# A change to a kernel

A Trainium2 kernel in raw Bass. Each change is traced through the code before it is run; then its result is given, and at the end why.

## The inputs

From the reference program:

~~~python
kernel_name = 'mk_gnn_ffn_d2_gnn_r8_f6a076'
~~~

The reference program's inputs, by name, type and shape:

~~~text
x: float32 [1250, 512]
src: int32 [40000]
dst: int32 [40000]
L0_gnn_Ws: float32 [8, 512, 64]
L0_gnn_Wb: float32 [8, 64]
L0_gnn_a_w: float32 [8, 128]
L0_gnn_a_b: float32 [8]
L0_ffn_Wg: float32 [512, 16]
L0_ffn_bg: float32 [16]
L0_ffn_We: float32 [16, 512, 512]
L0_ffn_be: float32 [16, 512]
L1_gnn_W: float32 [512, 512]
L1_gnn_b: float32 [512]
L1_ffn_Wr: float32 [512, 8]
L1_ffn_br: float32 [8]
L1_ffn_W1: float32 [8, 512, 512]
L1_ffn_b1: float32 [8, 512]
L1_ffn_W2: float32 [8, 512, 512]
L1_ffn_b2: float32 [8, 512]
~~~

## The kernel

This version passes the check below. Parts that the changes do not touch are left out, as marked.

~~~python
import math
import numpy as np
import concourse.bass as bass
from concourse import mybir
from contextlib import ExitStack
F32 = mybir.dt.float32
F16 = mybir.dt.float16
I32 = mybir.dt.int32
ALU = mybir.AluOpType
ACT = mybir.ActivationFunctionType
AX = mybir.AxisListType
P = 128
NODES, D = 1250, 512
T = (NODES + P - 1) // P
NP = T * P
LAST = NODES - (T - 1) * P
K = D // P
EDGES = 40000
CH = 3
GE = CH * P
NG = (EDGES + GE - 1) // GE
GLAST = EDGES - (NG - 1) * GE
WN = 16
NW = NP // WN
RW = WN * T
NPAIR = NG + NW - 1
LB = 8
# ... lines 28 to 34 stand in the diff
S1 = 208
SPILL = E1 * S1
NO = (NODES - S1 + P - 1) // P
ROW = D + 3 + E1
FAR = 4096
WS = 256.0
RZ = 4
BY_ACT = (1, 3, 4, 5, 7, 9)
STEEP = 1e30
RX = 4
# ... lines 45 to 51 stand in the diff
                   Wr_d, br_d, W1_d, b1_d, W2_d, b2_d, out_d):
    ctx = ExitStack()
    with ctx:
        def sb(name, shape, dt=F32):
            return ctx.enter_context(nc.sbuf_tensor(name, shape, dt))
        sems = {}
        def sem(name):
            if name not in sems:
                sems[name] = ctx.enter_context(nc.semaphore(name))
            return sems[name]
        def carve(region, at, shape, dt=F32):
            n = int(np.prod(shape))
            words = n if dt in (F32, I32) else (n + 1) // 2
            v = region[:, at:at + words]
            if dt != F32:
                v = v.bitcast(dt)
            if len(shape) > 1:
                names = " ".join(f"a{i}" for i in range(len(shape)))
                v = v.rearrange(f"p ({names}) -> p {names}", **{f"a{i}": s for i, s in enumerate(shape)})
            return v, at + words
        row = sb("row", [P, T, ROW])
        x = row[:, :, 0:D]
        ident = sb("ident", [P, P])
        ident16 = sb("ident16", [P, P], F16)
        tri = sb("tri", [P, P])
        ones = sb("ones", [P, P])
        zero16 = sb("zero16", [P, 400], F16)
        xh_ring = sb("xh_ring", [P, 2, D])
        xT_ring = sb("xT_ring", [P, 2, K, P])
# ... lines 81 to 100 left out
        C, o = carve(mid, 0, [T, NP], F16)
        gWT, o = carve(mid, o, [K, D])
        free0 = o
        hp, o = carve(mid, o, [T, 2, D], F16)
# ... lines 105 to 107 left out
        z0, o = carve(mid, o, [NP], F16)
        big = sb("big", [P, E1 * K * D])
        src_i, o = carve(big, 0, [GE], I32)
        dst_i, o = carve(big, o, [GE], I32)
        lo_i, o = carve(big, o, [GE], I32)
        hi_i, o = carve(big, o, [GE], I32)
        w_i, o = carve(big, o, [GE], I32)
        lo_f, o = carve(big, o, [GE])
        q_f, o = carve(big, o, [GE])
        iota_lo, o = carve(big, o, [P], F16)
# ... lines 118 to 124 stand in the diff
        from_, o = carve(big, o, [NPAIR])
        inside, o = carve(big, o, [NPAIR])
        tv, o = carve(big, o, [NPAIR])
        wneg, o = carve(big, o, [NPAIR])
        wk, o = carve(big, o, [NPAIR], I32)
        W0, o = carve(big, o, [K, H, F])
        VP, o = carve(big, 0, [T, 2, H, 2, FE], F16)
        nacc, o = carve(big, o, [T, H, FE])
        z1, o = carve(big, o, [NP], F16)
        unit = 2 * K * D
        W32 = [carve(big, i * unit, [2, K, D])[0] for i in range(3)] + \
              [carve(mid, unit // 2 + i * unit, [2, K, D])[0] for i in range(3)]
        W16 = [[carve(big, 3 * unit + l * K * D, [2, K, D], F16)[0] for l in range(2)],
               [carve(mid, 0, [2, K, D], F16)[0], carve(mid, unit // 2 + 3 * unit, [2, K, D], F16)[0]]]
        aux = sb("aux", [P, T * D])
        thr_bc, _ = carve(aux, 0, [2, NP])
        x2T, _ = carve(aux, 0, [T, K, P])
        xs, o = carve(aux, 0, [RX, 2, ROW])
        ids, o = carve(aux, o, [RX, 2], I32)
        Wb_bc, o = carve(aux, 2 * NP, [H, F])
# ... lines 145 to 147 left out
        raw1, o = carve(aux, 2 * NP, [T, 2, FE])
        junk, o = carve(aux, o, [NP], F16)
        work = sb("work", [P, 2 * T * FE + RZ * NP // 2])
        vtmp, o = carve(work, 0, [2, T, FE])
        cz, o = carve(work, o, [RZ, NP], F16)
        xT16, o = carve(work, 0, [2, 2, K, S1], F16)
# ... lines 154 to 156 left out
        W0T, _ = carve(work, 0, [2, D])
        thrT, _ = carve(work, 0, [NP])
        hs, o = carve(work, 0, [2, D])
        rtmp, o = carve(work, o, [2, D])
        gW, _ = carve(work, 1812, [K, D])
        zero, _ = carve(work, NP, [1, ROW])
        raw = [raw0, raw1]
        zmask = [z0, z1]
        at = 0
        Wa, at = carve(small, at, [K, 2 * H])
        cb, at = carve(small, at, [2 * H])
        ab_bc, at = carve(small, at, [H])
        sc, at = carve(small, at, [T, 2 * H])
        atb, at = carve(small, at, [T, H])
        thr, at = carve(small, at, [T, H])
        asmax, at = carve(small, at, [H])
        cs, at = carve(small, at, [H])
        zz, at = carve(small, at, [T, H])
        ll, at = carve(small, at, [T, H])
        e1t, at = carve(small, at, [T, H])
        e2t, at = carve(small, at, [T, H])
        d1t, at = carve(small, at, [T, H])
        A1, at = carve(small, at, [T, H])
        A2, at = carve(small, at, [T, H])
        B1, at = carve(small, at, [T, H])
        B2, at = carve(small, at, [T, H])
        steep, at = carve(small, at, [T, H])
        grp, at = carve(small, at, [8])
        kt, at = carve(small, at, [MAXPASS])
        npass, at = carve(small, at, [1], I32)
        rden, at = carve(small, at, [H])
        msum, at = carve(small, at, [T, K])
        mean, at = carve(small, at, [K])
        gt, at = carve(small, at, [4, E0])
        gs, at = carve(small, at, [8])
        gidx, at = carve(small, at, [1], I32)
        at = 0
        lg, at = carve(small, at, [T, E1])
        mx10, at = carve(small, at, [T])
        em, at = carve(small, at, [T])
        oh, at = carve(small, at, [T, E1])
        osum, at = carve(small, at, [T, E1])
        eq, at = carve(small, at, [T, E1])
        rank, at = carve(small, at, [T])
        first, at = carve(small, at, [T])
        over, at = carve(small, at, [T])
        pos, at = carve(small, at, [T], I32)
        cmp_, at = carve(small, at, [E1, NO])
        tl, at = carve(small, at, [E1])
        cum, at = carve(small, at, [E1])
        base, at = carve(small, at, [E1])
        tcmp, at = carve(small, at, [NO, E1 - 1])
        te_f, at = carve(small, at, [NO])
        te, at = carve(small, at, [NO], I32)
        nspill, at = carve(small, at, [1], I32)
        b1o, at = carve(small, at, [K])
        gsum, at = carve(small, at, [RX, 2])
        gate, at = carve(small, at, [RX, 2])
        gate_ws, at = carve(small, at, [RX, 2])
# ... lines 216 to 218 left out
        bank = [ctx.enter_context(nc.psum_tensor(f"bank{i}", [P, 512], F32)) for i in range(8)]
        thr_d = nc.dram_tensor("thr_scratch", [H, NP], F32, kind="Internal").ap()
# ... lines 221 to 223 left out
        block = ctx.enter_context(nc.Block())
        def at_least(eng, name, value):
            if isinstance(value, int) and value <= 0:
                return
# ... lines 228 to 233 stand in the diff
        def _(sp):
            sp.wait_ge(sem("edge_pads"), 2)
            full = (NG - 1) * GE
            for i_d, i_sb in ((src_d, src_i), (dst_d, dst_i)):
                sp.dma_start(i_sb[0:NG - 1, :], i_d[0:full].rearrange("(g e) -> g e", e=GE)).then_inc(sem("ld_edges"), 16)
                sp.dma_start(i_sb[NG - 1:NG, 0:GLAST], i_d[full:EDGES].rearrange("(g e) -> g e", g=1)).then_inc(sem("ld_edges"), 16)
            for k in range(K):
                sp.dma_start(W0[:, k, :, :], Ws_d[:, k * P:(k + 1) * P, :].rearrange("h p f -> p h f")).then_inc(sem("ld_w0"), 16)
# ... lines 242 to 249 left out
            sp.dma_start(gW, gW_d.rearrange("(k p) i -> p k i", p=P)).then_inc(sem("ld_gw"), 16)
            for dst, src in ((gb_bc[:, :], gb_d.partition_broadcast(P)),
# ... lines 252 to 256 left out
                sp.dma_start(dst, src).then_inc(sem("ld_w1"), 16)
# ... lines 258 to 269 left out
            sp.dma_start(We, We_d[bass.ds(e, 1), :, :].rearrange("a (k p) o -> p (a k) o", p=P)).then_inc(sem("ld_we"), 16)
            sp.dma_start(be_bc[:, :], be_d[bass.ds(e, 1), :].rearrange("a o -> (a o)").partition_broadcast(P)).then_inc(sem("ld_we"), 16)
# ... lines 272 to 304 left out
            sp.sem_inc(sem("o_done"), 1)
            with sp.If(n > 0):
                sp.wait_ge(sem("o_scattered"), 16 * T)
                with sp.Fori(0, n) as i:
                    sp.wait_ge(sem("o_done"), i + 1)
                    sp.sem_inc(sem("sp_step"), 1)
                    e = sp.value_load(te[0:1, bass.ds(i, 1)], min_val=0, max_val=E1 - 1)
                    sp.dma_start(W32[0][:, 0, :, :], W1_d[bass.ds(e, 1), :, :].rearrange("a (k p) f -> p (a k) f", p=P)).then_inc(sem("o_ld"), 16)
                    sp.dma_start(W32[0][:, 1, :, :], W2_d[bass.ds(e, 1), :, :].rearrange("a (k p) f -> p (a k) f", p=P)).then_inc(sem("o_ld"), 16)
                    sp.dma_start(gb_bc[:, :], b2_d[bass.ds(e, 1), :].rearrange("a o -> (a o)").partition_broadcast(P)).then_inc(sem("o_ld"), 16)
                    sp.dma_start(xs[:, 0, 0, :], xp_d[bass.ds(i * P + SPILL, P), :]).then_inc(sem("o_ld"), 16)
                sp.wait_ge(sem("o_done"), n + 1)
                sp.sem_inc(sem("sp_step"), 1)
        @block.gpsimd
        def _(g):
            nc.gpsimd.memset(src_i[96:NG, :], 0).then_inc(sem("edge_pads"), 1)
            nc.gpsimd.memset(dst_i[96:NG, :], NP).then_inc(sem("edge_pads"), 1)
# ... lines 322 to 325 left out
            nc.gpsimd.memset(ident[:, :], 0.0).then_inc(sem("pc"), 1)
            g.wait_ge(sem("pc"), 2)
            nc.gpsimd.affine_select(out=tri[:, :], in_=ones[:, :], compare_op=ALU.is_gt, fill=0.0,
                                    base=0, pattern=[[1, P]], channel_multiplier=-1)
            nc.gpsimd.affine_select(out=ident[:, :], in_=ident[:, :], compare_op=ALU.not_equal, fill=1.0,
                                    base=0, pattern=[[-1, P]], channel_multiplier=1).then_inc(sem("pc"), 1)
# ... lines 332 to 334 left out
            nc.gpsimd.iota(iota_q, [[1, RW]], base=1, **kw).then_inc(sem("consts"), 1)
            nc.gpsimd.memset(C.bitcast(F32), 0.0).then_inc(sem("C_zeroed"), 1)
# ... lines 337 to 342 left out
            nc.gpsimd.affine_select(out=valid[:, :], in_=ones[:, 0:1], compare_op=ALU.is_gt, fill=0.0,
                                    base=LAST, pattern=[[0, 1]], channel_multiplier=-1)
# ... lines 345 to 348 left out
            nc.gpsimd.tensor_copy(ident16[:, :], ident[:, :]).then_inc(sem("pool_ready"), 1)
            g.wait_ge(sem("asmax"), 1)
            nc.gpsimd.partition_all_reduce(cs, asmax, P, bass.bass_isa.ReduceOp.max).then_inc(sem("cs_ready"), 1)
            g.wait_ge(sem("exps"), 1)
            g.wait_ge(sem("evacA"), T)
            def value(i):
# ... lines 355 to 357 left out
                nc.gpsimd.tensor_tensor(vtmp[:, i % 2, :, :], Wx[:, :, h, :],
                                        bc((B1, B2)[b][:, :, h], [P, T, FE]), ALU.mult).then_inc(sem("v_made"), 1)
# ... lines 360 to 364 left out
            def numer(h):
                g.wait_ge(sem("raw_made"), 4 * (h + 1))
                r = raw[h % 2]
                nc.gpsimd.tensor_tensor(r[:, :, 0, :], r[:, :, 0, :], bc(A1[:, :, h], [P, T, FE]), ALU.mult).then_inc(sem("pn"), 1)
                nc.gpsimd.tensor_tensor(r[:, :, 1, :], r[:, :, 1, :], bc(A2[:, :, h], [P, T, FE]), ALU.mult).then_inc(sem("pn"), 1)
# ... lines 370 to 383 left out
            for s in range(T):
                d = C[:, s, s * P:(s + 1) * P]
                last = nc.gpsimd.tensor_tensor(d, d, ident16[:, :], ALU.add)
            last.then_inc(sem("loops"), 1)
# ... lines 388 to 421 left out
            n = g.value_load(nspill[0:1, 0:1], min_val=0, max_val=NO)
            with g.If(n > 0):
                g.wait_ge(sem("o_pos"), 1)
                for t in range(T):
                    m = P if t < T - 1 else LAST
                    nc.gpsimd.indirect_dma_start(xp_d, bass.IndirectOffsetOnAxis(ap=pos[0:m, t:t + 1], axis=0),
                                                 row[0:m, t, :], None, bounds_check=SPILL + NO * P - 1,
                                                 oob_is_err=False).then_inc(sem("o_scattered"), 16)
                with g.Fori(0, n) as i:
                    g.wait_ge(sem("o_res"), i + 1)
                    g.sem_inc(sem("pool_step"), 1)
                    nc.gpsimd.indirect_dma_start(out_d, bass.IndirectOffsetOnAxis(ap=ids[:, 0, 0:1], axis=0),
# ... lines 434 to 436 left out
                    g.sem_inc(sem("o_done"), 1)
        @block.scalar
        def _(a):
            act = nc.scalar.activation
            def ln_sqrt(n):
                a.wait_ge(sem("ln_var"), n + 1)
                act(sd[:, n % 2:n % 2 + 1], ve[:, n % 2:n % 2 + 1], ACT.Sqrt).then_inc(sem("ln_sd"), 1)
# ... lines 444 to 455 stand in the diff
                    a.wait_ge(sem("a_zeroed"), 1)
                    flat_a = a_blk.rearrange("p b c -> p (b c)")
                    for c in range(2):
                        for h in range(2):
                            r = slice(h * F, (h + 1) * F)
                            act(flat_a[r, c * H + h::2 * H + 2], bank[5][r, 256 + c * K:256 + (c + 1) * K], ACT.Copy)
                    act(WbT, bank[5][:, 256 + 2 * K:256 + 3 * K], ACT.Copy).then_inc(sem("a_spread"), 1)
                if b < 2:
                    for k in (2 * b, 2 * b + 1):
                        a.wait_ge(sem("w0T_psum"), k + 1)
                        if k >= 2:
                            a.wait_ge(sem("w0T_used"), k - 1)
                        act(W0T[:, k % 2, :], bank[6 + k % 2][:, :], ACT.Copy).then_inc(sem("w0T_ready"), 1)
                else:
# ... lines 470 to 479 stand in the diff
                    t = BEGIN[b - 1]
# ... lines 481 to 490 stand in the diff
                        act(thrT[0:H, i * 512:i * 512 + n * P], bank[5 + i][0:H, 0:n * P], ACT.Copy).then_inc(sem("thrT_ready"), 1)
            a.wait_ge(sem("exp_in"), 1)
            act(B1, d1t, ACT.Exp)
            act(B2, d1t, ACT.Exp, scale=SLOPE)
            act(A1, e1t, ACT.Exp)
            act(A2, e2t, ACT.Exp).then_inc(sem("exps"), 1)
# ... lines 497 to 504 stand in the diff
                act(VP[:, :, 0, h, b, :], vtmp[:, i % 2, :, :], ACT.Copy).then_inc(sem("v_hi"), 1)
            def raw_copy(h):
                if h >= 2:
                    a.wait_ge(sem("nacc_made"), h - 1)
                for b in range(4):
                    n3 = min(3, T - 3 * b)
                    a.wait_ge(sem("acc_done"), h + 1)
                    act(raw[h % 2][:, 3 * b:3 * b + n3, :, :],
                        bank[4 * (h % 2) + b][:, 0:n3 * 2 * FE].rearrange("p (t b f) -> p t b f", b=2, f=FE),
                        ACT.Copy).then_inc(sem("raw_made"), 1)
# ... lines 515 to 521 left out
            a.wait_ge(sem("hist_done"), 1)
# ... lines 523 to 534 left out
            def degree(s):
                if s:
                    a.wait_ge(sem("deg_made"), s)
                act(junk, C[:, s, :], ACT.Copy, accum_out=deg[:, s:s + 1]).then_inc(sem("deg_made"), 1)
# ... lines 539 to 549 left out
            for t in range(T + 1):
# ... lines 551 to 555 left out
                if t >= 1:
                    a.wait_ge(sem("hs_made"), t)
                    act(hp[:, t - 1, 0, :], hs[:, (t - 1) % 2, :], ACT.Copy).then_inc(sem("h_hi"), 1)
            def w_hi(e, l):
# ... lines 560 to 563 left out
                if l:
                    act(w, w, ACT.Copy, scale=WS).then_inc(sem("w_scaled"), 1)
                    a.wait_ge(sem("w_scaled"), e + 1)
                act(W16[e % 2][l][:, 0, :, :], w, ACT.Copy, scale=1.0 if l else WS).then_inc(sem(f"w_hi{l}"), 1)
# ... lines 568 to 584 left out
            act(b1T[:, :, :].rearrange("p e k -> p (e k)"), bank[7][:, 0:E1 * K], ACT.Copy).then_inc(sem("b1_made"), 1)
# ... lines 586 to 592 left out
            def x_hi(e):
                if e >= 2:
                    a.wait_ge(sem("m1_done"), 2 * (e - 1))
                for q in range(2):
                    a.wait_ge(sem("xs_psum"), 2 * e + q + 1)
                    act(xT16[:, e % 2, 0, 2 * q:2 * q + 2, :], bank[q][:, 0:2 * S1].rearrange("p (k m) -> p k m", k=2),
                        ACT.Copy).then_inc(sem("x_hi"), 1)
# ... lines 600 to 625 left out
            with a.If(n > 0):
                with a.Fori(0, n) as i:
                    a.wait_ge(sem("o_ld"), 64 * i + 64)
                    a.sem_inc(sem("act_step"), 1)
                    act(xs[:, 0, 0, D + 3:ROW], xs[:, 0, 0, D + 3:ROW], ACT.Exp, accum_out=gsum[:, 0, 0:1]).then_inc(sem("o_summed"), 1)
                    a.wait_ge(sem("o_xT_psum"), i + 1)
                    a.sem_inc(sem("act_step"), 1)
                    act(xT_ring[:, 0, :, :], bank[0][:, :].rearrange("p (k m) -> p k m", k=K), ACT.Copy).then_inc(sem("o_xT"), 1)
                    a.wait_ge(sem("o_m1"), i + 1)
                    a.sem_inc(sem("act_step"), 1)
                    for f in range(K):
                        act(xT_ring[:, 1, f, :], bank[2][:, f * P:(f + 1) * P], ACT.Relu, bias=b1o[:, f:f + 1]).then_inc(sem("o_hT"), 1)
        @block.vector
        def _(v):
            V = nc.vector
            count = [0]
            def link(ins):
                count[0] += 1
                ins.then_inc(sem("dve"), 1)
                v.wait_ge(sem("dve"), count[0])
# ... lines 646 to 651 left out
            def ln_norm(n, xt, dst, keep=None):
# ... lines 653 to 658 left out
                V.tensor_scalar(dst, xt, m, r, ALU.subtract, ALU.mult).then_inc(sem("xh_made"), 1)
# ... lines 660 to 671 left out
            def evac_a(t):
                v.wait_ge(sem("linA"), t + 1)
                V.tensor_tensor(Wx[:, t, :, 0:F], bank[2 + t % 2][:, :].rearrange("p (h f) -> p h f", h=H), Wb_bc, ALU.add)
                V.tensor_tensor(sc[:, t, :], bank[4 + t % 2][:, 0:2 * H], cb, ALU.add).then_inc(sem("evacA"), 1)
            def scores():
                v.wait_ge(sem("evacA"), T)
                link(V.tensor_tensor(atb, sc[:, :, 0:H], ab_bc.unsqueeze(1).to_broadcast([P, T, H]), ALU.add))
                V.tensor_scalar(thr, atb, -1.0, None, ALU.mult).then_inc(sem("thr_made"), 1)
                V.tensor_scalar(steep, sc[:, :, H:2 * H], STEEP, None, ALU.mult)
                V.tensor_reduce(asmax, sc[:, :, H:2 * H].rearrange("p t h -> p h t"), AX.X, ALU.max).then_inc(sem("asmax"), 1)
            def exponents():
# ... lines 683 to 686 left out
                link(V.scalar_tensor_tensor(ll, zz, SLOPE, zz, ALU.mult, ALU.max))
                V.tensor_tensor(e1t, zz, ll, ALU.subtract)
                V.scalar_tensor_tensor(e2t, zz, SLOPE, ll, ALU.mult, ALU.subtract).then_inc(sem("exp_in"), 1)
# ... lines 690 to 692 left out
            link(V.tensor_scalar(kt[0:1, :], iotaK[0:1, 0:MAXPASS], float(NPAIR), None, ALU.mult))
# ... lines 694 to 696 left out
            def pair_tables(p):
# ... lines 698 to 700 left out
                V.tensor_scalar(grp[gp, 5:6], grp[gp, 5:6], -float(RW), None, ALU.mult)
                V.tensor_scalar(from_[gp, :], iotaK[gp, :], grp[gp, 3:4], None, ALU.is_ge).then_inc(sem("g2"), 1)
                v.wait_ge(sem("g2"), p + 1)
                V.scalar_tensor_tensor(inside[gp, :], iotaK[gp, :], grp[gp, 4:5], from_[gp, :], ALU.is_lt, ALU.mult)
                V.tensor_scalar(tv[gp, :], iotaK[gp, :], -float(RW), grp[gp, 5:6], ALU.mult, ALU.add).then_inc(sem("g3"), 1)
                v.wait_ge(sem("g3"), p + 1)
# ... lines 707 to 713 stand in the diff
                    V.tensor_copy(loT.rearrange("p (k j) c -> p k j c", j=CH)[:, :, j:j + n, :],
                                  bc(lo_ps[:, 0:NPAIR * n].rearrange("p (j k) -> p k j", j=n), twice(n)))
                    ins = V.tensor_scalar(qT.rearrange("p (k j) c -> p k j c", j=CH)[:, :, j:j + n, :],
                                          bc(q_ps[:, 0:NPAIR * n].rearrange("p (j k) -> p k j", j=n), twice(n)),
                                          0.0, RW + 1.0, ALU.max, ALU.min)
                ins.then_inc(sem("tables"), 1)
                v.wait_ge(sem("tables"), p + 1)
            def onehot(out, values, picked, n, width):
                shape = [P, n, width // 2, 2]
                return V.tensor_tensor(out.rearrange("p c (v two) -> p c v two", two=2),
                                       values.rearrange("p (v two) -> p v two", two=2).unsqueeze(1).to_broadcast(shape),
                                       picked.unsqueeze(2).to_broadcast(shape), ALU.is_equal)
            def onehots(base, off, slot, depth):
# ... lines 727 to 744 stand in the diff
                if b in BEGIN:
                    ln_stats(BEGIN[b], x[:, BEGIN[b], :])
                onehots(b * LB, b * LB, b % 2, 2)
                if b - 1 in BEGIN:
                    t = BEGIN[b - 1]
                    ln_norm(t, x[:, t, :], xh_ring[:, t % 2, :])
                if b - 3 in BEGIN:
# ... lines 752 to 774 stand in the diff
                for s in range(T):
                    i = h * T + s
                    if i >= RZ:
                        v.wait_ge(sem("cz_used"), i - RZ + 1)
                    if s in BY_ACT:
                        m = h * len(BY_ACT) + BY_ACT.index(s)
                        v.wait_ge(sem("z_made"), m + 1)
                        V.tensor_tensor(cz[:, i % RZ, :], zmask[m % 2], C[:, s, :], ALU.mult).then_inc(sem("cz_made"), 1)
                    else:
                        V.scalar_tensor_tensor(cz[:, i % RZ, :], thr_bc[:, h % 2, :], sc[:, s, H + h:H + h + 1],
                                               C[:, s, :], ALU.is_le, ALU.mult).then_inc(sem("cz_made"), 1)
            v.wait_ge(sem("nacc_made"), H)
            def token_sum(t):
                v.wait_ge(sem("xT_ready"), T + t + 1)
                V.tensor_reduce(msum[:, t, :], x2T[:, t, :, :], AX.X, ALU.add)
            for t in range(T):
                v.wait_ge(sem("U_done"), t + 1)
                for g2 in range(2):
                    hh = slice(4 * g2, 4 * g2 + 4)
                    ins = V.tensor_tensor(num[:, hh, :], bank[2 * (t % 2) + g2][:, 0:4 * FE].rearrange("p (h f) -> p h f", f=FE),
                                          bc(A2[:, t, hh], [P, 4, FE]), ALU.mult)
# ... lines 796 to 800 left out
                link(V.tensor_tensor(num[:, :, 0:F], num[:, :, 0:F], bc(rden, [P, H, F]), ALU.mult))
# ... lines 802 to 815 left out
            V.tensor_scalar(mean, mean, 1.0 / NODES, None, ALU.mult).then_inc(sem("mean_ready"), 1)
# ... lines 817 to 840 left out
            def message(t):
# ... lines 842 to 846 left out
                V.tensor_scalar(hs[:, t % 2, :], hs[:, t % 2, :], dis[:, t:t + 1], None, ALU.mult).then_inc(sem("hs_made"), 1)
# ... lines 848 to 852 left out
            def split_w1(e):
                v.wait_ge(sem("w_hi0"), e + 1)
                w = W16[e % 2][0]
                V.scalar_tensor_tensor(w[:, 1, :, :], W32[e % RW32][:, 0, :, :], WS, w[:, 0, :, :],
                                       ALU.mult, ALU.subtract).then_inc(sem("w_lo0"), 1)
# ... lines 858 to 938 left out
            def result(e):
                r = e % RX
                v.wait_ge(sem("b2_used"), e + 1)
                for j, m in enumerate((P, S1 - P)):
                    v.wait_ge(sem("m2_done"), 2 * e + j + 1)
                    V.scalar_tensor_tensor(xs[0:m, r, j, 0:D], bank[4 + 2 * (e % 2) + j][0:m, :], gate_ws[0:m, r, j:j + 1],
                                           xs[0:m, r, j, 0:D], ALU.mult, ALU.add).then_inc(sem("res_made"), 1)
# ... lines 946 to 966 left out
            with v.If(n > 0):
# ... lines 968 to 974 left out
                with v.Fori(0, n) as i:
                    v.wait_ge(sem("o_ld"), 64 * i + 64)
                    v.sem_inc(sem("dve_step"), 1)
# ... lines 978 to 980 left out
                    V.tensor_scalar(xh_ring[:, 0, :], xs[:, 0, 0, 0:D], xs[:, 0, 0, D:D + 1], xs[:, 0, 0, D + 1:D + 2],
                                    ALU.subtract, ALU.mult).then_inc(sem("o_normed"), 1)
                    v.wait_ge(sem("o_normed"), i + 1)
                    v.sem_inc(sem("dve_step"), 1)
                    v.wait_ge(sem("o_summed"), i + 1)
                    v.sem_inc(sem("dve_step"), 1)
                    V.reciprocal(gate[:, 0, 0:1], gsum[:, 0, 0:1]).then_inc(sem("o_gate"), 1)
                    v.wait_ge(sem("o_gate"), i + 1)
                    v.sem_inc(sem("dve_step"), 1)
                    V.scalar_tensor_tensor(xs[:, 0, 0, 0:D], gb_bc[:, :], gate[:, 0, 0:1],
                                           xs[:, 0, 0, 0:D], ALU.mult, ALU.add).then_inc(sem("o_bias"), 1)
                    v.wait_ge(sem("o_bias"), i + 1)
                    v.sem_inc(sem("dve_step"), 1)
                    v.wait_ge(sem("o_m2"), i + 1)
                    v.sem_inc(sem("dve_step"), 1)
                    V.scalar_tensor_tensor(xs[:, 0, 0, 0:D], bank[4][:, :], gate[:, 0, 0:1],
                                           xs[:, 0, 0, 0:D], ALU.mult, ALU.add).then_inc(sem("o_res"), 1)
        @block.tensor
        def _(pe):
            mm = nc.tensor.matmul
            def transposes(src, b, name):
                for k in range(K):
                    ins = nc.tensor.transpose(b[:, k * P:(k + 1) * P], src[:, k * P:(k + 1) * P], ident[:, :])
                ins.then_inc(sem(name), 1)
            def tile_T(n, src, b):
                pe.wait_ge(sem("xh_made"), n + 1)
                if n >= 2:
                    pe.wait_ge(sem("xT_ready"), n - 1)
                transposes(src, b, "xt_psum")
            def linear(lhs, rhs, out, name=None):
                for k in range(K):
                    ins = mm(out, lhs[:, k, :], rhs(k), start=k == 0, stop=k == K - 1)
                if name:
                    ins.then_inc(sem(name), 1)
            pe.wait_ge(sem("pc"), 3)
# ... lines 1016 to 1039 stand in the diff
                for i, n in enumerate((4, 4, 2)):
                    for q in range(n):
                        ins = nc.tensor.transpose(bank[5 + i][0:H, q * P:(q + 1) * P], thr[:, 4 * i + q, :], ident[:, :])
                    ins.then_inc(sem("thrT_psum"), 1)
            def pair_matmuls(p):
                pe.wait_ge(sem("picks"), p + 1)
                for j in range(CH):
                    e = slice(j * P, (j + 1) * P)
                    o = slice(j % 2 * NPAIR, (j % 2 + 1) * NPAIR)
                    lo_ps, q_ps = table_banks(j)
                    mm(lo_ps[:, o], lo_f[0:NG, e], inside[0:NG, :], start=True, stop=True)
# ... lines 1051 to 1063 stand in the diff
                    pe.wait_ge(sem("ld_a"), 16 * 3)
                    for c in range(3):
                        ins = nc.tensor.transpose(bank[5][:, 256 + c * K:256 + (c + 1) * K], a_nat[0:K, c, :, :].rearrange("b h f -> b (h f)"),
                                                  ident[0:K, 0:K])
                    ins.then_inc(sem("a_psum"), 1)
                else:
                    pe.wait_ge(sem("a_spread"), 1)
                    weights_of(2 * b - 2)
                    weights_of(2 * b - 1)
                if b < 2:
                    for k in (2 * b, 2 * b + 1):
                        transposes(W0[:, k, :, :].rearrange("p h f -> p (h f)"), bank[6 + k % 2], "w0T_psum")
                else:
                    for i in range(K):
                        ins = mm(bank[5][:, K * 2 * H:(K + 1) * 2 * H], WbT[:, i:i + 1].to_broadcast([P, P]), a_blk[:, i, :],
                                 start=i == 0, stop=i == K - 1)
                    ins.then_inc(sem("wa_psum"), 1)
            def weights_of(k):
                pe.wait_ge(sem("w0T_ready"), k + 1)
                for b in range(K):
# ... lines 1084 to 1111 stand in the diff
                if h >= 2:
                    pe.wait_ge(sem("raw_made"), 4 * (h - 1))
                for b in range(4):
                    w = min(3, T - 3 * b) * 2 * FE
                    mm(bank[4 * (h % 2) + b][:, 0:w], zero16[:, 0:P], zero16[:, 0:w], start=True, stop=False)
                pe.wait_ge(sem("v_lo"), 2 * h + 2)
                for s in range(T):
                    i = h * T + s
                    pe.wait_ge(sem("cz_made"), i + 1)
                    for t in range(T):
                        for part in range(2):
                            ins = mm(acc_region(h, t), cz[:, i % RZ, t * P:(t + 1) * P],
# ... lines 1124 to 1127 left out
                pe.sem_inc(sem("acc_done"), 1)
            def all_edges(t):
                if t >= 2:
                    pe.wait_ge(sem("U_used"), t - 1)
                for g2 in range(2):
                    for s in range(T):
                        for part in range(2):
                            ins = mm(bank[2 * (t % 2) + g2][:, 0:4 * FE].rearrange("p (h f) -> p h f", f=FE), C[:, s, t * P:(t + 1) * P],
# ... lines 1136 to 1152 left out
            mm(bank[7][:, 0:1], ones[0:1, :], gs[0:1, 4:5], start=True, stop=True).then_inc(sem("gate_bc"), 1)
            pe.wait_ge(sem("ld_we"), 32)
            def ff(t):
                pe.wait_ge(sem("xT_ready"), T + t + 1)
# ... lines 1157 to 1159 left out
            def lin_c(t):
                pe.wait_ge(sem("xT_ready"), 2 * T + t + 1)
# ... lines 1162 to 1181 left out
            def lin_d(t):
                pe.wait_ge(sem("xT_ready"), 3 * T + t + 1)
# ... lines 1184 to 1208 left out
            mm(bank[6][:, 0:E1], ones[:, :], osum[:, T - 1, :], start=True, stop=True).then_inc(sem("total_psum"), 1)
            nc.tensor.transpose(bank[7][:, 0:E1 * K], b1_nat[:, :], ident[0:E1 * K, 0:E1 * K]).then_inc(sem("b1_psum"), 1)
# ... lines 1211 to 1257 left out
            with pe.If(n > 0):
                with pe.Fori(0, n) as i:
                    pe.wait_ge(sem("o_normed"), i + 1)
                    pe.sem_inc(sem("pe_step"), 1)
# ... lines 1262 to 1265 left out
                    pe.sem_inc(sem("pe_step"), 1)
# ... lines 1267 to 1272 left out
                    pe.sem_inc(sem("pe_step"), 1)
# ... lines 1274 to 1277 left out
def kernel(**inputs):
# ... lines 1279 to 1282 left out
    for name in _INS:
        a = np.ascontiguousarray(inputs[name])
        arrays[f"in_{name}"] = a
        args.append(nc.dram_tensor(f"in_{name}", a.shape, mybir.dt.from_np(a.dtype), kind="ExternalInput").ap())
    args.append(nc.dram_tensor("out", (NODES, D), F32, kind="ExternalOutput").ap())
# ... lines 1288 to 1290 left out
~~~

## The check

Each version is built for the chip and then run in the instruction-level simulator with its race detector on. The run must end, and the outputs must be finite and agree with the reference within bounds. A version can fail by a data race, a semaphore race, a deadlock, NaN or inf, wrong values, a read of memory that it has not written, or a refusal by the build. The simulator fills memory that was never written with NaN and refuses most reads of bytes that still belong to an earlier tile. The race detector takes semaphore waits and drains, with what follows from them, as order. Queue order serves between TensorE's matmuls and transposes, except in the row-tile case below; on another engine it does not order a compute instruction's write after an earlier compute instruction's read, whatever the distance. It also counts as data races, when nothing orders them, two engines on one PSUM bank and 32-partition quadrant, reads included; two matmuls from different row tiles of one tiling mode into one bank and quadrant; and two Pool instructions in which different Q7 cores both read or both write the same 16 partitions, the cores being counted from each operand's start partition. A wait on an engine's compute instruction covers its earlier compute instructions. Most reads of SBUF or PSUM bytes last written under another tensor's name are refused, padding included.

## Change 1, to the kernel above

~~~diff
--- before.py
+++ after.py
@@ -28,7 +28,6 @@
 LC = LB * CH
 NB = NPAIR // LB
 MAXPASS = (NG * NW + NPAIR - 1) // NPAIR
-RS = 2 * LB
 H, F = 8, 64
 FE = F + 1
 E0, E1 = 16, 8
@@ -45,7 +44,7 @@
 RW32 = 6
 BEGIN = {1 + t: t for t in range(T)}
 B_GW = max(BEGIN) + 2
-B_CS = B_GW + 2
+B_CS = B_GW + K
 EPS = 1e-5
 SLOPE = 0.2
 def gnn_ffn_kernel(nc, x_d, src_d, dst_d, Ws_d, Wb_d, aw_d, ab_d, Wg_d, bg_d, We_d, be_d, gW_d, gb_d,
@@ -118,7 +117,6 @@
         iota_q, o = carve(big, o, [RW], F16)
         L_ring, o = carve(big, o, [2, LC, P], F16)
         R_ring, o = carve(big, o, [2, LC, RW], F16)
-        stage, o = carve(big, o, [RS, T, WN], F16)
         loT, o = carve(big, o, [NPAIR * CH, 2], F16)
         qT, o = carve(big, o, [NPAIR * CH, 2], F16)
         iotaK, o = carve(big, o, [NPAIR])
@@ -228,6 +226,13 @@
             eng.wait_ge(sem(name), value)
         def bc(ap, shape):
             return ap.unsqueeze(len(ap.shape)).to_broadcast(shape)
+        def targets(engine, off):
+            _, at = nc.values_load_multi_w_load_instructions(
+                wk[0:1, bass.ds(off, LB)], engines=[engine], min_val=0, max_val=NP - WN,
+                skip_runtime_bounds_check_because="the groups' windows come from targets in 0 to NP, clipped to the last window")
+            return at
+        def counts_at(at):
+            return C[:, :, bass.ds(at, WN)]
         def acc_region(h, t):
             return bank[4 * (h % 2) + t // 3][:, (t % 3) * 2 * FE:(t % 3 + 1) * 2 * FE]
         @block.sync
@@ -444,12 +449,13 @@
             def ln_copy(n, b, dst):
                 a.wait_ge(sem("xt_psum"), n + 1)
                 act(dst, b[:, :].rearrange("p (k m) -> p k m", k=K), ACT.Copy).then_inc(sem("xT_ready"), 1)
-            def stage_batch(base, slot, depth):
+            def write_batch(base, at, middle):
                 for k in range(LB):
                     a.wait_ge(sem("counted"), base + (k + 1))
-                    at_least(a, "added", base + (k + 1 - depth))
-                    act(stage[:, slot * LB + k, :, :], bank[k % 2][:, 0:RW].rearrange("p (d s) -> p s d", s=T),
-                        ACT.Copy).then_inc(sem("staged"), 1)
+                    act(counts_at(at[k]), bank[k % 2][:, 0:RW].rearrange("p (d s) -> p s d", s=T),
+                        ACT.Copy).then_inc(sem("written"), 1)
+                    if k == LB // 2 - 1:
+                        middle()
             def score_weights(b):
                 if b == 0:
                     a.wait_ge(sem("a_psum"), 1)
@@ -470,10 +476,15 @@
                     a.wait_ge(sem("wa_psum"), 1)
                     act(Wa.rearrange("p k c -> p (k c)"), bank[5][:, 0:K * 2 * H], ACT.Copy)
                     act(cb, bank[5][:, K * 2 * H:(K + 1) * 2 * H], ACT.Copy).then_inc(sem("wa_ready"), 1)
+            a.wait_ge(sem("tables"), 1)
+            at = [targets(mybir.EngineType.Activation, 0)]
             for b in range(NB):
                 if b in BEGIN:
                     ln_sqrt(BEGIN[b])
-                stage_batch(b * LB, b % 2, RS)
+                def middle():
+                    if b + 1 < NB:
+                        at.append(targets(mybir.EngineType.Activation, (b + 1) * LB))
+                write_batch(b * LB, at[b], middle)
                 if b < 3:
                     score_weights(b)
                 if b - 1 in BEGIN:
@@ -481,10 +492,10 @@
                     if t >= 2:
                         a.wait_ge(sem("linA"), t - 1)
                     ln_copy(t, bank[6 + t % 2], xT_ring[:, t % 2, :, :])
-                if b == B_GW:
-                    for k in range(K):
-                        a.wait_ge(sem("gwT_psum"), k + 1)
-                        act(gWT[:, k, :], bank[6 + k % 2][:, :], ACT.Copy).then_inc(sem("gwT_ready"), 1)
+                if b - B_GW in range(K):
+                    k = b - B_GW
+                    a.wait_ge(sem("gwT_psum"), k + 1)
+                    act(gWT[:, k, :], bank[6 + k % 2][:, :], ACT.Copy).then_inc(sem("gwT_ready"), 1)
                 if b == B_CS:
                     for i, n in enumerate((4, 4, 2)):
                         a.wait_ge(sem("thrT_psum"), i + 1)
@@ -497,8 +508,12 @@
             n = a.value_load(npass[0:1, 0:1], min_val=1, max_val=MAXPASS)
             with a.If(n > 1):
                 with a.Fori(1, n) as p:
+                    a.wait_ge(sem("tables"), p + 1)
+                    a.sem_inc(sem("act_step"), 1)
                     with a.Fori(0, NB) as i:
-                        stage_batch(p * NPAIR + i * LB, 0, LB)
+                        write_batch(p * NPAIR + i * LB, targets(mybir.EngineType.Activation, i * LB), lambda: None)
+            a.wait_ge(sem("written"), n * NPAIR)
+            a.sem_inc(sem("hist_done"), 1)
             def hi(i):
                 h, b = divmod(i, 2)
                 a.wait_ge(sem("v_made"), i + 1)
@@ -707,7 +722,7 @@
                 V.tensor_scalar(grp[gp, 3:4], grp[gp, 3:4], -float(NPAIR), None, ALU.add)
                 V.tensor_tensor(wneg[gp, :], tv[gp, :], inside[gp, :], ALU.mult).then_inc(sem("picks"), 1)
                 v.wait_ge(sem("table_psum"), p + 1)
-                V.tensor_scalar(wk[0:1, :], bank[4][0:1, 0:NPAIR], -1.0 / RW, 0.25, ALU.mult, ALU.add)
+                V.tensor_scalar(wk[0:1, :], bank[4][0:1, 0:NPAIR], -1.0 / T, 0.25, ALU.mult, ALU.add)
                 twice = lambda n: [P, NPAIR, n, 2]
                 for n, j in ((2, 0), (1, 2)):
                     lo_ps, q_ps = table_banks(j)
@@ -727,18 +742,7 @@
                 at_least(v, "counted", base - (depth - 1) * LB)
                 onehot(L_ring[:, slot, :, :], iota_lo, loT[:, bass.ds(off * CH, LC), :], LC, P)
                 onehot(R_ring[:, slot, :, :], iota_q, qT[:, bass.ds(off * CH, LC), :], LC, RW).then_inc(sem("onehots"), LB)
-            def windows(off):
-                return [v.value_load(wk[0:1, bass.ds(off + k, 1)], min_val=0, max_val=NW - 1) for k in range(LB)]
-            def add_batch(base, at, slot):
-                for k in range(LB):
-                    v.wait_ge(sem("staged"), base + (k + 1))
-                    at_least(v, "added", base + k)
-                    if not isinstance(base, int):
-                        v.sem_inc(sem("dve_step"), 1)
-                    dst = C[:, :, bass.ds(at[k] * WN, WN)]
-                    V.tensor_tensor(dst, dst, stage[:, slot * LB + k, :, :], ALU.add).then_inc(sem("added"), 1)
             pair_tables(0)
-            v.wait_ge(sem("C_zeroed"), 1)
             for b in range(NB):
                 if b == 1:
                     v.wait_ge(sem("ld_x"), 32)
@@ -752,23 +756,16 @@
                     evac_a(BEGIN[b - 3])
                     if BEGIN[b - 3] == T - 1:
                         scores()
-                if b:
-                    add_batch((b - 1) * LB, windows((b - 1) * LB), (b - 1) % 2)
             exponents()
-            add_batch((NB - 1) * LB, windows((NB - 1) * LB), (NB - 1) % 2)
             v.wait_ge(sem("npass_ready"), 1)
             n = v.value_load(npass[0:1, 0:1], min_val=1, max_val=MAXPASS)
             with v.If(n > 1):
                 with v.Fori(1, n) as p:
-                    v.wait_ge(sem("added"), p * NPAIR)
+                    v.wait_ge(sem("written"), p * NPAIR)
                     pair_tables(p)
                     v.sem_inc(sem("dve_step"), 1)
                     with v.Fori(0, NB) as i:
                         onehots(p * NPAIR + i * LB, i * LB, 0, 1)
-                        v.sem_inc(sem("dve_step"), 1)
-                        add_batch(p * NPAIR + i * LB, windows(i * LB), 0)
-            v.wait_ge(sem("added"), n * NPAIR)
-            v.sem_inc(sem("hist_done"), 1)
             v.wait_ge(sem("hist_done"), 1)
             for h in range(H):
                 v.wait_ge(sem(f"thr_ld{h % 2}"), 16 * (h // 2 + 1))
@@ -1016,24 +1013,27 @@
             pe.wait_ge(sem("n_ready"), 1)
             mm(bank[5][0:NG, 0:1], tri[0:NG, 0:NG], grp[0:NG, 2:3], start=True, stop=True)
             mm(bank[4][0:1, 32:33], ones[0:NG, 0:1], grp[0:NG, 2:3], start=True, stop=True).then_inc(sem("rb_psum"), 1)
-            def lin_a(t):
-                if t == 0:
-                    pe.wait_ge(sem("wa_ready"), 1)
-                pe.wait_ge(sem("xT_ready"), t + 1)
-                if t >= 2:
-                    pe.wait_ge(sem("evacA"), t - 1)
-                xT = xT_ring[:, t % 2, :, :]
-                linear(xT, lambda k: W0[:, k, :, :].rearrange("p h f -> p (h f)"), bank[2 + t % 2][:, :])
-                linear(xT, lambda k: Wa[:, k, :], bank[4 + t % 2][:, 0:2 * H], "linA")
-            def second_weights():
-                pe.wait_ge(sem("xT_ready"), T)
-                pe.wait_ge(sem("ld_gw"), 16)
-                for k in range(K):
-                    if k >= 2:
-                        pe.wait_ge(sem("gwT_ready"), k - 1)
-                    for o in range(K):
-                        ins = nc.tensor.transpose(bank[6 + k % 2][:, o * P:(o + 1) * P], gW[:, o, k * P:(k + 1) * P], ident[:, :])
-                    ins.then_inc(sem("gwT_psum"), 1)
+            def lin_a(t, k):
+                if k == 0:
+                    if t == 0:
+                        pe.wait_ge(sem("wa_ready"), 1)
+                    pe.wait_ge(sem("xT_ready"), t + 1)
+                    if t >= 2:
+                        pe.wait_ge(sem("evacA"), t - 1)
+                xT = xT_ring[:, t % 2, k, :]
+                mm(bank[2 + t % 2][:, :], xT, W0[:, k, :, :].rearrange("p h f -> p (h f)"), start=k == 0, stop=k == K - 1)
+                ins = mm(bank[4 + t % 2][:, 0:2 * H], xT, Wa[:, k, :], start=k == 0, stop=k == K - 1)
+                if k == K - 1:
+                    ins.then_inc(sem("linA"), 1)
+            def second_weights(k):
+                if k == 0:
+                    pe.wait_ge(sem("xT_ready"), T)
+                    pe.wait_ge(sem("ld_gw"), 16)
+                if k >= 2:
+                    pe.wait_ge(sem("gwT_ready"), k - 1)
+                for o in range(K):
+                    ins = nc.tensor.transpose(bank[6 + k % 2][:, o * P:(o + 1) * P], gW[:, o, k * P:(k + 1) * P], ident[:, :])
+                ins.then_inc(sem("gwT_psum"), 1)
             def thresholds():
                 pe.wait_ge(sem("thr_made"), 1)
                 pe.wait_ge(sem("gwT_ready"), K)
@@ -1051,13 +1051,16 @@
                     mm(q_ps[:, o], q_f[0:NG, e], inside[0:NG, :], start=True, stop=False)
                     mm(q_ps[:, o], ones[0:NG, :], wneg[0:NG, :], start=False, stop=True)
                 mm(bank[4][0:1, 0:NPAIR], ones[0:NG, 0:1], wneg[0:NG, :], start=True, stop=True).then_inc(sem("table_psum"), 1)
-            def count_pair(base, slot, k):
+            def count(base, slot, k):
                 pe.wait_ge(sem("onehots"), base + (k + 1))
-                at_least(pe, "staged", base + (k - 1))
+                at_least(pe, "written", base + (k - 1))
                 for j in range(CH):
-                    ins = mm(bank[k % 2][:, 0:RW], L_ring[:, slot, k * CH + j, :], R_ring[:, slot, k * CH + j, :],
-                             start=j == 0, stop=j == CH - 1)
-                ins.then_inc(sem("counted"), 1)
+                    mm(bank[k % 2][:, 0:RW], L_ring[:, slot, k * CH + j, :], R_ring[:, slot, k * CH + j, :],
+                       start=j == 0, stop=False)
+            def merge(base, k, at):
+                at_least(pe, "written", base + k)
+                mm(bank[k % 2][:, 0:RW].rearrange("p (d s) -> p s d", s=T), ident16[:, :], counts_at(at[k]),
+                   start=False, stop=True).then_inc(sem("counted"), 1)
             def score_weights(b):
                 if b == 0:
                     pe.wait_ge(sem("ld_w0"), 16 * (K + 2))
@@ -1084,28 +1087,45 @@
                     ins = mm(bank[5][:, k * 2 * H:(k + 1) * 2 * H], W0T[:, k % 2, b * P:(b + 1) * P], a_blk[:, b, :],
                              start=b == 0, stop=b == K - 1)
                 ins.then_inc(sem("w0T_used"), 1)
+            def between(b, k):
+                if k < K and b - 2 in BEGIN:
+                    lin_a(BEGIN[b - 2], k)
+                if k == K and b - 1 in BEGIN:
+                    t = BEGIN[b - 1]
+                    tile_T(t, xh_ring[:, t % 2, :], bank[6 + t % 2])
+                if k == LB - 2:
+                    if b < 3:
+                        score_weights(b)
+                    if b - B_GW in range(K):
+                        second_weights(b - B_GW)
+                    if b == B_CS:
+                        thresholds()
             pair_matmuls(0)
+            pe.wait_ge(sem("tables"), 1)
+            pe.wait_ge(sem("C_zeroed"), 1)
+            pe.wait_ge(sem("pool_ready"), 1)
+            at = targets(mybir.EngineType.PE, 0)
+            count(0, 0, 0)
             for b in range(NB):
                 for k in range(LB):
-                    count_pair(b * LB, b % 2, k)
-                    if k == LB // 2 - 1 and b - 2 in BEGIN:
-                        lin_a(BEGIN[b - 2])
-                if b < 3:
-                    score_weights(b)
-                if b - 1 in BEGIN:
-                    t = BEGIN[b - 1]
-                    tile_T(t, xh_ring[:, t % 2, :], bank[6 + t % 2])
-                if b == B_GW:
-                    second_weights()
-                if b == B_CS:
-                    thresholds()
+                    merge(b * LB, k, at)
+                    if k + 1 < LB:
+                        count(b * LB, b % 2, k + 1)
+                    elif b + 1 < NB:
+                        at = targets(mybir.EngineType.PE, (b + 1) * LB)
+                        count((b + 1) * LB, (b + 1) % 2, 0)
+                    between(b, k)
             n = pe.value_load(npass[0:1, 0:1], min_val=1, max_val=MAXPASS)
             with pe.If(n > 1):
                 with pe.Fori(1, n) as p:
                     pair_matmuls(p)
+                    pe.wait_ge(sem("tables"), p + 1)
+                    pe.sem_inc(sem("pe_step"), 1)
                     with pe.Fori(0, NB) as i:
+                        at = targets(mybir.EngineType.PE, i * LB)
                         for k in range(LB):
-                            count_pair(p * NPAIR + i * LB, 0, k)
+                            count(p * NPAIR + i * LB, 0, k)
+                            merge(p * NPAIR + i * LB, k, at)
             pe.wait_ge(sem("hist_done"), 1)
             pe.wait_ge(sem("thrT_ready"), 3)
             for h in range(H):
~~~

### Trace

1. The hunks in order:
- Constants: `RS` goes. `B_CS = B_GW + K`, so B_GW = 12 and B_CS = 16 (was 14).
- `big`: `stage` (1280 words) goes, so everything from `loT` on moves down.
- Helpers: `targets` loads eight offsets from `wk` on one engine; `counts_at` is `C[:, :, at:at+16]`.
- ACT: `stage_batch` becomes `write_batch`, PSUM straight into C, sem `written`. The gWT copies spread over b = 12..15. ACT now raises `hist_done`.
- DVE: `wk` scale goes from -1/RW to -1/T. `windows`, `add_batch` and the `C_zeroed` wait go.
- PE: `lin_a` and `second_weights` are split by k. `count` leaves its group open and `merge` adds old C through `ident16`. `between` interleaves the rest.

2. Sizes: T=10, NP=1280, NG=105, NW=80, RW=160, NPAIR=184, LB=8, NB=23. The `wk` source sums `-RW * window`. For window 79: -12640 * -0.1 + 0.25 = 1264.25, giving 1264 = NP - WN, the stated max. Window 0 gives 0. A pair with nothing inside gives 0 and adds zero counts to window 0. The later `at[k] * WN` is gone with `windows`, so the scale is applied once.

3. Layout of the merge: the output view `"p (d s) -> p s d"` has shape [128,10,16] with steps 1 and 10. `counts_at` has shape [128,10,16]. Element (s,d) lands in column 10d+s, the same column from which ACT writes (s,d) back. Stationary and moving are both F16, N = 160, and the output is fp32 in one bank. DMA and Pool are absent from PSUM. Integer counts times an exact identity stay exact.

4. Is the merge really an accumulation? `count` has `start=j == 0`, which clears the bank's bits and sets those of columns 0..159. j=1,2 add, and `merge` with `start=False` adds on set bits. Between these, `lin_a` uses banks 2..5, `tile_T` 6/7 and the rest of `between` banks 5..7. Nothing else with start enters bank k%2 before the merge.

5. Does anything order the C read-modify-write when adjacent pairs share a window? Pair 0: merge needs no `written`, counted=1, ACT writes, written=1. Pair 1: `count` needs written>=0 (skipped), and merge 1 needs written>=1, so it sees pair 0's data. ACT's write 1 waits counted>=2. Middle, base=80, k=4: count waits written>=83 (pair 82, same bank, is number 83), merge waits >=84. Last, base=176, k=7: merge waits 183. WAW on ACT also follows this loop. Every edge is a completion semaphore.

6. Across batches: after merge 7 of b, `count((b+1)*LB, ..., 0)` waits written >= base-1, which is the pair last in bank 0. `at` is replaced only after merge 7 has used it. ACT keeps `at[b]` and appends `at[b+1]` at k=3.

7. First use of C and `ident16`: PE waits `C_zeroed` and `pool_ready` before the first merge. ACT reaches C only after `counted`, so the memset is covered transitively. Pool raises `pool_ready` before its `asmax` wait, so the printed lines show no cycle there; lines 345 to 348 are not visible.

8. `wk` readers: PE and ACT wait `tables`, whose DVE increment follows the `wk` write. On a later pass DVE waits written >= p*NPAIR. ACT's loads precede those writes, and PE's loads precede merges that ACT waited for. The rewrite is ordered, and the same chain covers `loT`, `qT` and `inside`. Both engines wait `tables` p+1 before loading in pass p.

9. `tile_T(0)` now comes at b=2, k=4, ahead of `score_weights(2)` at k=6, where `w0T_ready` 3 is awaited. Bank 6 still holds the W0 transpose of k=2 that ACT copies after batch 1. Is PE's overwrite unordered? `merge(16, 4)` first waits written>=20, and ACT's batch 2 writes follow its `score_weights(1)` copies. A wait on an engine's compute instruction covers its earlier compute instructions, so bank 6 is free. `tile_T(1)` in bank 7 at b=3 is later still.

10. Do the waits at k=6 cycle?
- b=0: only loads are awaited.
- b=1: `a_spread` and `w0T_ready` 1,2 come from ACT after batch 0.
- b=2: `w0T_ready` 3,4 come after batch 1. These need `w0T_used` 1 and 2, which PE gave at b=1. ACT's `wa_psum` wait stands after batch 2's writes, so it must not block merge 7: PE raises `wa_psum` first and then merge(16,7), whose `written` 23 ACT gives after `counted` 23 from merge(16,6), before its `wa_psum` wait.
- `xh_made` 1 at b=2, k=4 comes from DVE iteration 2, which needs counted>=8 and `ln_sd` from ACT at b=1.

11. `lin_a(t)` runs at b=t+3, k=0..3. `xT_ready` t+1 comes from ACT at b=t+2. Its two groups stay open across k in banks 2+t%2 and 4+t%2. Bank 5 is used by `score_weights` only up to b=2, and `evacA` t-1 frees the parity. DVE `evac_a(t)` is at b=t+4 and reads the other parity from `lin_a(t+1)`, so the banks differ.

12. Second weights: b=12 waits `xT_ready` 10, given at b=11. b=14 waits `gwT_ready` 1, given after batch 12; b=15 waits 2. `thresholds` at b=16 waits `gwT_ready` 4, given after batch 15, and `thr_made`, from DVE at b=13. Banks 5..7 are read out by then. ACT reads thrT at b=16 after its batch. PE proceeds to k=7, whose `written` 135 ACT gives after `counted` 135 from merge(128,6), which is ahead of `thresholds` on PE.

13. DVE ring writes: `onehots(b)` waits counted (b-1)*8, i.e. all of batch b-2, the same slot. `counted` now sits on the merge, after the matmuls that read the ring. In later passes depth 1 waits counted>=base.

14. Moved layout: `loT` is now 9744..10296, `qT` 10296..10848, W0 11952..14000. VP covers 0..10400, so it newly overlaps `loT` and part of `qT`. ACT waits `written` n*NPAIR before any VP copy, and each written follows the DVE one-hot reads. `lin_a` finished with W0 long before `nacc`. Everything lies in the one tensor `big`.

15. Removed waits on DVE: `staged`, `added`, `C_zeroed`. DVE next touches C after `hist_done`, raised after `written` n*NPAIR, which covers ACT's writes and PE's gW reads under `cz`. The shown xh_ring write also has counted behind it: tile_T(t-2) is at k=4 of batch t, before that batch's last merge. No shown line still waits on `staged` or `added`; lines left out cannot be checked.

16. Register use: ACT has up to 12 offsets still to use, PE 8 at a time. The Trainium skill does not say how many registers there are.

17. The riskiest new access is the PE read of C against ACT's previous write; `at_least(pe, "written", base + k)` closes it. The second is bank 6 at `tile_T(0)`, closed by merge 4's wait. No fault follows from the printed lines. What remains is the builder's handling of eight-value loads and unseen lines. The forecast is a pass.

Verdict before the run: it passes the check (chance of passing: 80 in 100).

### Result

The version passed the check. It also gave the right result on a Trainium2 chip.

## Why change 1 passed

A near version deadlocked:

~~~text
DeadlockException: Deadlock detected!
simulate(): machine quiescent with 33 timeline(s) still parked — deadlock:
  core 0 I-11200: parked on SemWait { wait: SyncWait { sync_type: semaphore, id: 174, ant_name: Some("counted"), wait_mode: sem_ge_imm, wait_value: Some(104), wait_reg: None }, receive_overhead_ns: 4 }
  core 0 I-266: parked on SemWait { wait: SyncWait { sync_type: semaphore, id: 151, ant_name: Some("exps"), wait_mode: sem_ge_imm, wait_value: Some(1), wait_reg: None }, receive_overhead_ns: 8 }
[cut]
~~~

From that version to this one:

~~~diff
--- before.py
+++ after.py
@@ -45,5 +45,5 @@
 BEGIN = {1 + t: t for t in range(T)}
 B_GW = max(BEGIN) + 2
-B_CS = B_GW + 2
+B_CS = B_GW + K
 EPS = 1e-5
 SLOPE = 0.2
@@ -493,8 +493,8 @@
                         a.wait_ge(sem("linA"), t - 1)
                     ln_copy(t, bank[6 + t % 2], xT_ring[:, t % 2, :, :])
-                if b == B_GW:
-                    for k in range(K):
-                        a.wait_ge(sem("gwT_psum"), k + 1)
-                        act(gWT[:, k, :], bank[6 + k % 2][:, :], ACT.Copy).then_inc(sem("gwT_ready"), 1)
+                if b - B_GW in range(K):
+                    k = b - B_GW
+                    a.wait_ge(sem("gwT_psum"), k + 1)
+                    act(gWT[:, k, :], bank[6 + k % 2][:, :], ACT.Copy).then_inc(sem("gwT_ready"), 1)
                 if b == B_CS:
                     for i, n in enumerate((4, 4, 2)):
@@ -1026,13 +1026,13 @@
                 if k == K - 1:
                     ins.then_inc(sem("linA"), 1)
-            def second_weights():
-                pe.wait_ge(sem("xT_ready"), T)
-                pe.wait_ge(sem("ld_gw"), 16)
-                for k in range(K):
-                    if k >= 2:
-                        pe.wait_ge(sem("gwT_ready"), k - 1)
-                    for o in range(K):
-                        ins = nc.tensor.transpose(bank[6 + k % 2][:, o * P:(o + 1) * P], gW[:, o, k * P:(k + 1) * P], ident[:, :])
-                    ins.then_inc(sem("gwT_psum"), 1)
+            def second_weights(k):
+                if k == 0:
+                    pe.wait_ge(sem("xT_ready"), T)
+                    pe.wait_ge(sem("ld_gw"), 16)
+                if k >= 2:
+                    pe.wait_ge(sem("gwT_ready"), k - 1)
+                for o in range(K):
+                    ins = nc.tensor.transpose(bank[6 + k % 2][:, o * P:(o + 1) * P], gW[:, o, k * P:(k + 1) * P], ident[:, :])
+                ins.then_inc(sem("gwT_psum"), 1)
             def thresholds():
                 pe.wait_ge(sem("thr_made"), 1)
@@ -1097,6 +1097,6 @@
                     if b < 3:
                         score_weights(b)
-                    if b == B_GW:
-                        second_weights()
+                    if b - B_GW in range(K):
+                        second_weights(b - B_GW)
                     if b == B_CS:
                         thresholds()
~~~

The easiest place to break is PE work put inside a batch before merge 7. ACT serves its other copies only after `write_batch` has seen `counted` for all eight pairs, so a PE wait at k = 6 for one of those copies may need only what ACT gives after an earlier batch. This rule comes from the code's waits.

In the near version `second_weights()` ran whole at b = 12, k = 6, and its third round waited `gwT_ready` 1. ACT raises that only after batch 12, whose last write waits `counted` 96 + 8 = 104. That increment belongs to `merge(96, 7)`, queued on PE behind `second_weights`. The message shows I-11200 parked on `counted` 104. It does not name the engine: ACT's last write of batch 12 waits for that value, and so does DVE before the `onehots` of batch 14 (112 - 8). I-266 on `exps` 1 is likely downstream.

With `if b - B_GW in range(K)` on both engines, PE waits `gwT_ready` 1 at b = 14 and 2 at b = 15. ACT gave them after batches 12 and 13. `B_CS = B_GW + K` puts `thresholds` at b = 16, after `gwT_ready` 4 from batch 15. At b = 14 its wait for 4 would form the same kind of cycle (not run).

The recurrence through C holds by `at_least(pe, "written", base + k)` in `merge`. The near run does not test that line.

The trace in hindsight. The forecast was right. Step 12 decided it against the near version's fault: `gwT_ready` 1 is awaited at b = 14 and given after batch 12, 2 at b = 15, and `thresholds` waits for 4 at b = 16. It did not spell out that the whole routine at b = 12 would block `counted` 104. Step 10 made the same test for the score weights, and step 5 closed the C recurrence with 84 and 183, its 83 being the reuse of the bank.



The result settles the doubts of step 16 on registers and of step 7 on the unseen Pool lines, for this build. The final step's doubt over eight-value loads is settled too. Steps 7 and 15 leaned in part on lines left out.

To carry over. When work on one engine is moved inside a batch that another engine serves strictly in order, check that each wait there is met by something that does not need the current batch's items still queued behind it, such as what is given after an earlier batch. A wait met only after the current batch's last item closes a cycle.
